# A change to a kernel

A Trainium2 kernel in Tile for eight cores. Each change is traced through the code before it is run; then its result is given, and at the end why.

## The reference

~~~python
import numpy as np
import jax
import jax.numpy as jnp
def _softmax(x, axis=-1):
    return jax.nn.softmax(x, axis=axis)
def _gelu(x):
    return jax.nn.gelu(x, approximate=True)
def _silu(x):
    return jax.nn.silu(x)
def _sigmoid(x):
    return jax.nn.sigmoid(x)
def _layernorm(x, axis=-1, eps=1e-05):
    m = jnp.mean(x, axis=axis, keepdims=True)
    v = jnp.var(x, axis=axis, keepdims=True)
    return (x - m) / jnp.sqrt(v + eps)
def _scatter_add(tgt, idx, src, axis=0):
    return tgt.at[idx].add(src)
def _segment_sum(src, seg, n):
    return jax.ops.segment_sum(src, seg, n)
kernel_name = 'mk_xattn_ffn_d1_seqx_r8_9951dc'
def setup_float32(seed: int=0):
    np.random.seed(seed)
    _w = jnp.asarray
    def _rec_inputs():
        import jax
        import jax.numpy as jnp
        _rk = jax.random.key(0)
        x = -0.000125 + 0.9999 * jax.random.normal(jax.random.fold_in(_rk, 1), (32, 64, 128), jnp.float32)
        _lenS = 64 - jax.random.randint(jax.random.fold_in(_rk, 7), (32,), 0, max(1, 64 // 4) + 1, jnp.int32)
        _lenS2 = 64 - jax.random.randint(jax.random.fold_in(_rk, 8), (32,), 0, max(1, 64 // 4) + 1, jnp.int32)
        _ctx_1024P = jax.random.normal(jax.random.fold_in(_rk, 11), (32, 16, 128), jnp.float32)
        _ctx_1024c = jax.random.dirichlet(jax.random.fold_in(_rk, 511), 0.3 * jnp.ones((16,), jnp.float32), (32, 64))
        _ctx_1024t = jnp.einsum('bsk,bkd->bsd', _ctx_1024c, _ctx_1024P)
        _ctx_1024t = _ctx_1024t * jax.lax.rsqrt(jnp.mean(jnp.square(_ctx_1024t)) + 1e-12) * 0.953939
        ctx_1024 = -1.52775e-05 + 0.999936 * (_ctx_1024t + 0.3 * jax.random.normal(jax.random.fold_in(_rk, 611), (32, 64, 128), jnp.float32))
        return (x, ctx_1024)
    x, ctx_1024 = _rec_inputs()
    def _L0_xattn_setup():
        import jax, jax.numpy as jnp
        import numpy as np
        D_MODEL = 128
        HEAD_SIZE = 128
        CONTEXT_SIZE = 128
        key = jax.random.key(0)
        kq, kk, kv, kwq, kwk, kwv = jax.random.split(key, 6)
        B, S = (32, 128)
        scale = 1.0 / np.sqrt(D_MODEL)
        return {'query': jax.random.normal(kq, (B, S, D_MODEL), dtype=jnp.float32), 'key': jax.random.normal(kk, (B, S, D_MODEL), dtype=jnp.float32), 'value': jax.random.normal(kv, (B, S, D_MODEL), dtype=jnp.float32), 'w_q': jax.random.normal(kwq, (D_MODEL, HEAD_SIZE), dtype=jnp.float32) * scale, 'w_k': jax.random.normal(kwk, (D_MODEL, HEAD_SIZE), dtype=jnp.float32) * scale, 'w_v': jax.random.normal(kwv, (D_MODEL, HEAD_SIZE), dtype=jnp.float32) * scale, 'mask': 1}
    _L0_xattn_all = _L0_xattn_setup()
    _L0_xattn_in = {k: v for k, v in _L0_xattn_all.items() if k in ('w_q', 'w_k', 'w_v')}
    del _L0_xattn_all
    def _L0_ffn_setup():
        import jax, jax.numpy as jnp
        import numpy as np
        D_MODEL = 128
        N_EXPERTS = 8
        TOP_K = 2
        HIDDEN = 4 * D_MODEL
        key = jax.random.key(0)
        ks = jax.random.split(key, 6)
        B, S = (2, 256)
        x = jax.random.normal(ks[0], (B, S, D_MODEL), dtype=jnp.float32)
        shared_w1 = jax.random.normal(ks[1], (HIDDEN, D_MODEL), dtype=jnp.float32) * 0.02
        shared_w2 = jax.random.normal(ks[2], (D_MODEL, HIDDEN), dtype=jnp.float32) * 0.02
        experts_w1 = jax.random.normal(ks[3], (N_EXPERTS, HIDDEN, D_MODEL), dtype=jnp.float32) * 0.02
        experts_w2 = jax.random.normal(ks[4], (N_EXPERTS, D_MODEL, HIDDEN), dtype=jnp.float32) * 0.02
        gate_w = jax.random.normal(ks[5], (N_EXPERTS, D_MODEL), dtype=jnp.float32) * 0.02
        return {'x': x, 'shared_w1': shared_w1, 'shared_w2': shared_w2, 'experts_w1': experts_w1, 'experts_w2': experts_w2, 'gate_w': gate_w}
    _L0_ffn_all = _L0_ffn_setup()
    _L0_ffn_in = {k: v for k, v in _L0_ffn_all.items() if k in ('shared_w1', 'shared_w2', 'experts_w1', 'experts_w2', 'gate_w')}
    del _L0_ffn_all
    return {'x': x, 'ctx_1024': ctx_1024, 'L0_xattn_w_q': _L0_xattn_in['w_q'], 'L0_xattn_w_k': _L0_xattn_in['w_k'], 'L0_xattn_w_v': _L0_xattn_in['w_v'], 'L0_ffn_shared_w1': _L0_ffn_in['shared_w1'], 'L0_ffn_shared_w2': _L0_ffn_in['shared_w2'], 'L0_ffn_experts_w1': _L0_ffn_in['experts_w1'], 'L0_ffn_experts_w2': _L0_ffn_in['experts_w2'], 'L0_ffn_gate_w': _L0_ffn_in['gate_w']}
def reference_float32(x, ctx_1024, L0_xattn_w_q, L0_xattn_w_k, L0_xattn_w_v, L0_ffn_shared_w1, L0_ffn_shared_w2, L0_ffn_experts_w1, L0_ffn_experts_w2, L0_ffn_gate_w):
    import jax
    import jax.numpy as jnp
    def _L0_xattn_ref(query, key, value, w_q, w_k, w_v, mask):
        import jax, jax.numpy as jnp
        import numpy as np
        D_MODEL = 128
        HEAD_SIZE = 128
        CONTEXT_SIZE = 128
        q = jnp.einsum('bsd,dh->bsh', query, w_q)
        k = jnp.einsum('bsd,dh->bsh', key, w_k)
        v = jnp.einsum('bsd,dh->bsh', value, w_v)
        scale = 1.0 / np.sqrt(query.shape[-1]).astype(np.float32)
        scores = jnp.einsum('bqh,bkh->bqk', q, k) * scale
        if mask:
            S = scores.shape[1]
            causal = jnp.tril(jnp.ones((S, S), dtype=bool))
            scores = jnp.where(causal, scores, -jnp.inf)
        attn = jax.nn.softmax(scores, axis=-1)
        out = jnp.einsum('bqk,bkh->bqh', attn, v)
        return out
    def _L0_ffn_ref(x, shared_w1, shared_w2, experts_w1, experts_w2, gate_w):
        import jax, jax.numpy as jnp
        import numpy as np
        D_MODEL = 128
        N_EXPERTS = 8
        TOP_K = 2
        HIDDEN = 4 * D_MODEL
        B, S, D = x.shape
        T = B * S
        x_flat = x.reshape(T, D)
        shared = jnp.einsum('td,dh->th', x_flat, shared_w1.T)
        shared = jnp.einsum('th,hd->td', jax.nn.silu(shared), shared_w2.T)
        gate_logits = x_flat @ gate_w.T
        top_k_gates, top_k_idx = jax.lax.top_k(gate_logits, TOP_K)
        top_k_gates = jax.nn.softmax(top_k_gates, axis=1)
        gates = jnp.zeros((T, N_EXPERTS), dtype=x.dtype)
        gates = gates.at[jnp.arange(T)[:, None], top_k_idx].set(top_k_gates)
        h = jnp.einsum('td,ehd->teh', x_flat, experts_w1)
        expert_out = jnp.einsum('teh,edh->ted', jax.nn.silu(h), experts_w2)
        selected = jnp.einsum('ted,te->td', expert_out, gates)
        return (shared + selected).reshape(B, S, D)
    x = x + _L0_xattn_ref(_layernorm(x, axis=-1), ctx_1024, ctx_1024, L0_xattn_w_q, L0_xattn_w_k, L0_xattn_w_v, 1)
    x = x + _L0_ffn_ref(_layernorm(x, axis=-1), L0_ffn_shared_w1, L0_ffn_shared_w2, L0_ffn_experts_w1, L0_ffn_experts_w2, L0_ffn_gate_w)
    return x
_drawn_inputs = setup_float32
def setup_float32(seed=0):
    import zlib
    import numpy as np
    out = dict(_drawn_inputs(seed))
    spreads = {}
    factors = {}
    for name, (base, spread) in spreads.items():
        noise = np.random.default_rng([zlib.crc32(name.encode()), seed]).standard_normal(out[name].shape)
        drawn = base * np.exp(spread * noise) if base else spread * noise
        out[name] = jnp.asarray(drawn.astype(out[name].dtype))
    for name, factor in factors.items():
        out[name] = (out[name] * factor).astype(out[name].dtype)
    return out
def setup_inputs():
    return {k: jnp.asarray(v).astype(jnp.bfloat16) for k, v in setup_float32(0).items()}
def reference(**inputs):
    out = reference_float32(**{k: v.astype(jnp.float32) for k, v in inputs.items()})
    return jax.tree.map(lambda v: v.astype(jnp.bfloat16), out)
~~~

## The kernel

This version passes the check below.

~~~python
import concourse.bass as bass
from concourse import mybir
from concourse.libnrt import CoreAddress, get_dma_mask_from_physical, logical_to_physical_core_id
BF = mybir.dt.bfloat16
F32 = mybir.dt.float32
U32 = mybir.dt.uint32
ALU = mybir.AluOpType
ACT = mybir.ActivationFunctionType
AX = mybir.AxisListType
ENG = mybir.EngineType
def input_shard_spec():
    eight = ("core_a", "core_b", "hbm")
    return {"x": (eight, None, None), "ctx_1024": (eight, None, None)}
def kernel(tc, ins, outs):
    nc = tc.nc
    P, D, T, E, H, HT = 128, 128, 2, 8, 512, 4
    out = outs[0]
    x_d = ins["x"][:, :, :].rearrange("b s d -> (b s) d").rearrange("(t p) d -> p t d", p=P)
    c_d = ins["ctx_1024"][:, :, :].rearrange("b s d -> (b s) d").rearrange("(t p) d -> p t d", p=P)
    with tc.sbuf_pool(name="sb", bufs=1) as sb, tc.sbuf_pool(name="work", bufs=3) as wk, \
            tc.manual_schedule(engines={ENG.PE, ENG.Activation, ENG.DVE, ENG.Pool, ENG.SP}):
        def t_(shape, dt, name):
            return sb.tile(shape, dt, name=name)
        fps_cm = tc.psum_pool(name="fps", bufs=1)
        fps = fps_cm.__enter__()
        def front(name, shape, dt=F32):
            return fps.tile(shape, dt, name=name, tag="f", bufs=7)
        X = t_([P, T, D], BF, "X")
        cT = t_([P, 1, T * P], BF, "cT")
        wq = t_([P, D], BF, "wq")
        wkk = t_([P, D], BF, "wkk")
        wv = t_([P, D], BF, "wv")
        gw = t_([E, D], BF, "gw")
        w1s = t_([P, 1, H], BF, "w1s")
        w2s = t_([P, HT, D], BF, "w2s")
        w1d = ins["L0_ffn_experts_w1"][:, :, :].rearrange("e h d -> (e h) d")
        w2d = ins["L0_ffn_experts_w2"][:, :, :].rearrange("e d h -> (e d) h")
        G = 4
        w1T = [t_([P, 1, G * H], BF, f"w1T{g}") for g in range(E // G)]
        w2T = [t_([P, HT, G * D], BF, f"w2T{g}") for g in range(E // G)]
        ident = t_([P, P], BF, "ident")
        cen = t_([P, P], BF, "cen")
        mask = t_([P, P], BF, "mask")
        iota = t_([P, E], F32, "iota")
        eps1 = t_([P, 1], F32, "eps1")
        junk = t_([P, 256], BF, "junk")
        NEG = -1e30
        nc.sync.dma_start(out=X[:], in_=x_d)
        nc.sync.dma_start(out=wq[:], in_=ins["L0_xattn_w_q"][:, :])
        nc.sync.dma_start_transpose(out=cT[:], in_=ins["ctx_1024"][:, :, :].rearrange("b s d -> (b s) d"))
        nc.gpsimd.dma_start(out=wkk[:], in_=ins["L0_xattn_w_k"][:, :])
        nc.scalar.preload_act_table_set("natural_log_exp_and_others")
        nc.sync.dma_start_transpose(out=w1s[:], in_=ins["L0_ffn_shared_w1"][:, :])
        nc.sync.dma_start_transpose(out=w1T[0][:], in_=w1d[0:G * H, :])
        nc.sync.dma_start_transpose(out=w2s[:], in_=ins["L0_ffn_shared_w2"][:, :])
        nc.sync.dma_start_transpose(out=w2T[0][:], in_=w2d[0:G * D, :])
        nc.sync.dma_start_transpose(out=w1T[1][:], in_=w1d[G * H:2 * G * H, :])
        nc.sync.dma_start_transpose(out=w2T[1][:], in_=w2d[G * D:2 * G * D, :])
        nc.vector.memset(junk[:], 0.0)
        nc.vector.memset(ident[:], 0.0)
        nc.vector.memset(eps1[:], 1e-5 * D)
        nc.vector.memset(mask[:], 0.0)
        nc.gpsimd.affine_select(out=ident[:], in_=ident[:], compare_op=ALU.not_equal, fill=1.0, base=0, pattern=[[-1, P]], channel_multiplier=1)
        nc.gpsimd.dma_start(out=wv[:], in_=ins["L0_xattn_w_v"][:, :])
        nc.gpsimd.affine_select(out=mask[:], in_=mask[:], compare_op=ALU.is_ge, fill=NEG, base=0, pattern=[[-1, P]], channel_multiplier=1)
        nc.gpsimd.memset(mask[64:128, 0:64], NEG)
        nc.gpsimd.dma_start(out=gw[:], in_=ins["L0_ffn_gate_w"][:, :])
        nc.gpsimd.iota(iota[:], pattern=[[1, E]], base=0, channel_multiplier=0, allow_small_or_imprecise_dtypes=True)
        nc.vector.tensor_scalar_add(cen[:], ident[:], -1.0 / D)
        xtp = front("xtp", [P, T, P], BF)
        dum = fps.tile([P, 512], F32, name="dum", tag="d", bufs=1)
        def spin(n, w=P):
            for _ in range(n):
                nc.tensor.matmul(dum[:, 0:w], lhsT=junk[:, 0:P], rhs=junk[:, 0:w], start=True, stop=True)
        def stats(st, mv, src):
            nc.vector.bn_stats(out=st, in_=src)
            nc.vector.bn_aggr(out=mv, in_=st)
        st1 = t_([P, T, 6], F32, "st1")
        mv1 = t_([P, T, 2], F32, "mv1")
        rs = t_([P, T], F32, "rs")
        lnv = t_([P, T], F32, "lnv")
        wqc = t_([P, P], BF, "wqc")
        xT = t_([P, T, P], BF, "xT")
        qT = t_([P, T, P], BF, "qT")
        kT = t_([P, T, P], BF, "kT")
        V = t_([P, T, P], BF, "V")
        spin(6, 256)
        wqcp = front("wqcp", [P, P])
        ktp = [front(f"ktp{t}", [P, P]) for t in range(T)]
        qtp = [front(f"qtp{t}", [P, P]) for t in range(T)]
        S0 = front("S0", [P, P])
        for t in range(T):
            nc.tensor.transpose(xtp[:, t, :], X[:, t, :], ident[:])
        nc.tensor.matmul(wqcp[:], lhsT=cen[:], rhs=wq[:], start=True, stop=True)
        nc.tensor.matmul(S0[:], lhsT=ident[:], rhs=mask[:], start=True, stop=False)
        for t in range(T):
            nc.vector.bn_stats(out=st1[:, t, :], in_=X[:, t, :])
        nc.vector.tensor_copy(xT[:, 0, :], xtp[:, 0, :])
        for t in range(T):
            nc.vector.bn_aggr(out=mv1[:, t, :], in_=st1[:, t, :])
        nc.scalar.copy(wqc[:], wqcp[:])
        nc.scalar.copy(xT[:, 1, :], xtp[:, 1, :])
        nc.scalar.activation(lnv[:], mv1[:, :, 1], ACT.Ln, bias=eps1[:], scale=float(D))
        S1 = front("S1", [P, P])
        S = [S0, S1]
        vp = front("vp", [P, T, P])
        nc.tensor.matmul(ktp[0][:], lhsT=wkk[:], rhs=cT[:, 0, 0:P], start=True, stop=True)
        nc.tensor.matmul(qtp[0][:], lhsT=wqc[:], rhs=xT[:, 0, :], start=True, stop=True)
        nc.tensor.matmul(ktp[1][:], lhsT=wkk[:], rhs=cT[:, 0, P:2 * P], start=True, stop=True)
        nc.tensor.matmul(qtp[1][:], lhsT=wqc[:], rhs=xT[:, 1, :], start=True, stop=True)
        for t in range(T):
            nc.vector.tensor_copy(kT[:, t, :], ktp[t][:])
            nc.scalar.copy(qT[:, t, :], qtp[t][:])
            if t == 0:
                nc.scalar.activation(rs[:], lnv[:], ACT.Exp, scale=-0.5)
        nrs = t_([P, T], F32, "nrs")
        nc.vector.tensor_scalar_mul(nrs[:], rs[:], -1.0)
        nc.tensor.matmul(S0[:], lhsT=qT[:, 0, :], rhs=kT[:, 0, :], start=False, stop=True)
        nc.tensor.matmul(S1[:], lhsT=ident[:], rhs=mask[:], start=True, stop=False)
        nc.tensor.matmul(S1[:], lhsT=qT[:, 1, :], rhs=kT[:, 1, :], start=False, stop=True)
        for t in range(T):
            nc.tensor.matmul(vp[:, t, :], lhsT=cT[:, 0, t * P:(t + 1) * P], rhs=wv[:], start=True, stop=True)
        spin(5)
        nmr = t_([P, T], F32, "nmr")
        pr = t_([P, T, P], BF, "pr")
        sm = t_([P, T], F32, "sm")
        low = t_([P, P], F32, "low")
        for t in range(T):
            nc.vector.tensor_scalar(low[:], S[t][:], nrs[:, t:t + 1], 3e38, ALU.mult, ALU.min, accum_out=nmr[:, t:t + 1])
        nc.scalar.activation(pr[:, 0, :], S[0][:], ACT.Exp, bias=nmr[:, 0:1], scale=rs[:, 0:1], accum_out=sm[:, 0:1])
        nc.scalar.copy(V[:], vp[:])
        nc.scalar.activation(pr[:, 1, :], S[1][:], ACT.Exp, bias=nmr[:, 1:2], scale=rs[:, 1:2], accum_out=sm[:, 1:2])
        ri = t_([P, T], F32, "ri")
        smb = t_([P, 1], BF, "smb")
        e2 = t_([P, 1], F32, "e2")
        dg = t_([P, P], BF, "dg")
        pT = t_([P, T, P], BF, "pT")
        x2 = t_([P, T, P], F32, "x2")
        st2 = t_([P, T, 6], F32, "st2")
        mv2 = t_([P, T, 2], F32, "mv2")
        r2 = t_([P, T], F32, "r2")
        xn = t_([P, T, P], BF, "xn")
        xnT = t_([P, T, P], BF, "xnT")
        ptp = [front(f"ptp{t}", [P, P], BF) for t in range(T)]
        op1 = front("op1", [P, P])
        gwp = front("gwp", [P, E], BF)
        z0 = front("z0", [P, P])
        gT = t_([P, E], BF, "gT")
        nc.tensor.transpose(ptp[0][:], pr[:, 0, :], ident[:])
        nc.vector.tensor_scalar_mul(dg[:], ident[:], sm[:, 0:1])
        nc.vector.tensor_copy(pT[:, 0, :], ptp[0][:])
        nc.tensor.transpose(gwp[:], gw[:], ident[0:E, 0:E])
        nc.scalar.copy(gT[:], gwp[:])
        spin(1)
        nc.tensor.matmul(z0[:], lhsT=dg[:], rhs=X[:, 0, :], start=True, stop=False)
        spin(1)
        nc.tensor.matmul(z0[:], lhsT=pT[:, 0, :], rhs=V[:, 0, :], start=False, stop=True)
        nc.tensor.transpose(ptp[1][:], pr[:, 1, :], ident[:])
        nc.scalar.copy(pT[:, 1, :], ptp[1][:])
        nc.vector.tensor_copy(smb[:], sm[:, 0:1])
        nc.vector.tensor_scalar(e2[:], smb[:], smb[:], 1e-5, ALU.mult, ALU.mult)
        nc.vector.reciprocal(ri[:, 0:1], smb[:])
        spin(5)
        nc.tensor.matmul(op1[:], lhsT=pT[:, 1, :], rhs=V[:, 1, :], start=True, stop=True)
        spin(7)
        fps_cm.__exit__(None, None, None)
        stats(st2[:, 0, :], mv2[:, 0, :], z0[:])
        nc.vector.reciprocal(ri[:, 1:2], sm[:, 1:2])
        nc.vector.tensor_scalar_mul(x2[:, 0, :], z0[:], ri[:, 0:1])
        nc.vector.scalar_tensor_tensor(x2[:, 1, :], op1[:], ri[:, 1:2], X[:, 1, :], ALU.mult, ALU.add)
        mhalf = t_([P, 1], F32, "mhalf")
        ve = t_([P, 1], F32, "ve")
        nc.gpsimd.memset(mhalf[:], -0.5)
        nc.scalar.activation(lnv[:, 0:1], mv2[:, 0, 1:2], ACT.Ln, bias=e2[:])
        nc.scalar.activation(r2[:, 0:1], lnv[:, 0:1], ACT.Exp, scale=-0.5)
        nc.scalar.preload_act_table_set("silu_and_others")
        nc.vector.tensor_scalar(xn[:, 0, :], z0[:], mv2[:, 0, 0:1], r2[:, 0:1], ALU.subtract, ALU.mult)
        nc.vector.bn_stats(out=st2[:, 1, :], in_=x2[:, 1, :])
        nc.vector.bn_aggr(out=mv2[:, 1, :], in_=st2[:, 1, :])
        nc.vector.tensor_scalar_add(ve[:], mv2[:, 1, 1:2], 1e-5)
        nc.gpsimd.tensor_tensor(r2[:, 1:2], ve[:], mhalf[:], op=ALU.pow)
        every = [t_([P // 2, 8, 2, D], BF, f"every{t}") for t in range(T)]
        with tc.psum_pool(name="ps", bufs=1) as ps:
            def big(name, shape, dt=F32):
                return ps.tile(shape, dt, name=name, tag="h", bufs=3)
            def small(name, shape, dt=F32):
                return ps.tile(shape, dt, name=name, tag="a", bufs=2)
            xnp0 = small("xnp0", [P, P], BF)
            nc.tensor.transpose(xnp0[:], xn[:, 0, :], ident[:])
            h_of = {i: big(f"h{i}", [P, 2, HT, P]) for i in range(2)}
            for k in range(HT):
                nc.tensor.matmul(h_of[1][:, 1, k, :], lhsT=junk[:, 0:P], rhs=junk[:, 0:P], start=True, stop=True)
            nc.vector.tensor_copy(xnT[:, 0, :], xnp0[:])
            nc.vector.tensor_scalar(xn[:, 1, :], x2[:, 1, :], mv2[:, 1, 0:1], r2[:, 1:2], ALU.subtract, ALU.mult)
            lgp = [None, None]
            def logits(t):
                lgp[t] = small(f"lgp{t}", [P, E])
                nc.tensor.matmul(lgp[t][:], lhsT=xnT[:, t, :], rhs=gT[:], start=True, stop=True)
            m8 = t_([P, T, 8], F32, "m8")
            i8 = t_([P, T, 8], U32, "i8")
            idf = t_([P, T, 2], F32, "idf")
            df = t_([P, T], F32, "df")
            th = t_([P, T], F32, "th")
            ga = t_([P, T, 2, E], F32, "ga")
            gs = t_([P, T, E], F32, "gs")
            gd = t_([P, T, E], F32, "gd")
            gates = t_([P, T, E], F32, "gates")
            lg = t_([P, T, E], F32, "lg")
            def route_lg(t):
                nc.vector.tensor_copy(lg[:, t, :], lgp[t][:])
            def route_a(t):
                nc.vector.tensor_tensor(df[:, t:t + 1], m8[:, t, 0:1], m8[:, t, 1:2], op=ALU.subtract)
                nc.vector.max_index(i8[:, t, :], m8[:, t, :], lg[:, t, :])
            def route_hot(t):
                eng = nc.vector if t == 0 else nc.gpsimd
                eng.tensor_copy(idf[:, t, :], i8[:, t, 0:2])
                for k in range(2):
                    eng.tensor_scalar(ga[:, t, k, :], iota[:], idf[:, t, k:k + 1], 0.5, ALU.is_equal, ALU.mult)
                eng.tensor_add(gs[:, t, :], ga[:, t, 0, :], ga[:, t, 1, :])
                eng.tensor_sub(gd[:, t, :], ga[:, t, 0, :], ga[:, t, 1, :])
            def route_act(t):
                nc.scalar.activation(th[:, t:t + 1], df[:, t:t + 1], ACT.Tanh, scale=0.5)
            def route_b(t):
                nc.vector.scalar_tensor_tensor(gates[:, t, :], gd[:, t, :], th[:, t:t + 1], gs[:, t, :], ALU.mult, ALU.add)
            groups = [[(0, -1)], [(0, 0), (0, 1)], [(0, 2), (0, 3)], [(1, -1), (1, 0)], [(1, 1), (1, 2)],
                      [(1, 3), (0, 4)], [(0, 5), (1, 5)], [(0, 6), (1, 4)], [(0, 7), (1, 6)], [(1, 7)]]
            acc = t_([P, T, D], F32, "acc")
            y = [t_([P, D], BF, f"y{t}") for t in range(T)]
            s_of, o_of = {}, {}
            n = len(groups)
            def up(i, only=None):
                if i not in h_of:
                    h_of[i] = big(f"h{i}", [P, 2, HT, P])
                h = h_of[i]
                for j, (t, e) in enumerate(groups[i]):
                    if only is not None and j != only:
                        continue
                    for k in range(HT):
                        if e < 0:
                            w = w1s[:, 0, k * P:(k + 1) * P]
                        else:
                            o = (e % G) * H + k * P
                            w = w1T[e // G][:, 0, o:o + P]
                        nc.tensor.matmul(h[:, j, k, :], lhsT=w, rhs=xnT[:, t, :], start=True, stop=True)
            def silu(i):
                m = len(groups[i])
                s = wk.tile([P, 2, HT, P], BF, name=f"s{i}", tag="s")
                nc.scalar.activation(s[:, 0:m], h_of[i][:, 0:m], ACT.Silu)
                s_of[i] = s
            def down(i):
                m = len(groups[i])
                if i == n - 2:
                    o = [big(f"o{i}a", [P, D])[:], small(f"o{i}b", [P, D])[:]]
                elif i == n - 1:
                    o = [big(f"o{i}", [P, D])[:]]
                else:
                    ot = small(f"o{i}", [P, 2, D])
                    o = [ot[:, j, :] for j in range(m)]
                for j, (t, e) in enumerate(groups[i]):
                    for k in range(HT):
                        if e < 0:
                            w = w2s[:, k, :]
                        else:
                            w = w2T[e // G][:, k, (e % G) * D:(e % G + 1) * D]
                        nc.tensor.matmul(o[j], lhsT=s_of[i][:, j, k, :], rhs=w, start=(k == 0), stop=(k == HT - 1))
                o_of[i] = o
            def fold(i, only=None):
                for j, (t, e) in enumerate(groups[i]):
                    if only is not None and j != only:
                        continue
                    o = o_of[i][j]
                    a = acc[:, t, :]
                    if e < 0:
                        nc.vector.tensor_add(a, o, x2[:, t, :])
                    else:
                        nc.vector.scalar_tensor_tensor(y[t][:] if e == E - 1 else a, o, gates[:, t, e:e + 1], a, ALU.mult, ALU.add)
            xnp1 = small("xnp1", [P, P], BF)
            seen = t_([P, 1], F32, "seen")
            up(0)
            silu(0)
            up(1)
            silu(1)
            logits(0)
            route_lg(0)
            up(2, 0)
            nc.tensor.transpose(xnp1[:], xn[:, 1, :], ident[:])
            up(2, 1)
            nc.vector.max(m8[:, 0, :], lg[:, 0, :])
            nc.vector.tensor_copy(xnT[:, 1, :], xnp1[:])
            route_a(0)
            route_act(0)
            silu(2)
            down(0)
            logits(1)
            route_lg(1)
            route_hot(0)
            fold(0)
            route_b(0)
            for i in range(n):
                if i > 0:
                    down(i)
                if i + 3 < n:
                    up(i + 3)
                    if i + 3 != 4:
                        silu(i + 3)
                if i == 3:
                    route_b(1)
                if i == n - 1:
                    nc.vector.tensor_copy(seen[:], o_of[i][0][:, 0:1])
                if i == 1:
                    nc.vector.max(m8[:, 1, :], lg[:, 1, :])
                    fold(i, 0)
                    route_a(1)
                    route_hot(1)
                    fold(i, 1)
                    route_act(1)
                    silu(4)
                elif i > 1:
                    fold(i)
            out_v = out[:, :, :].rearrange("b s d -> (b s) d").rearrange("(r t a b) d -> t a r (b d)", r=8, t=T, b=2)
            with tc.collective(replica_groups=[list(range(8))], shared_outs=[e[:] for e in every], sems=T) as cc:
                for arm in tc.SwitchCoreId([ENG.Pool, ENG.SP], n=128):
                    me = arm.logical % 8
                    here = int(arm) % 128
                    there = logical_to_physical_core_id(arm.logical - me, arm.node_id_4)
                    to = CoreAddress.from_physical(there)
                    mask_ = get_dma_mask_from_physical(here, there)
                    for t in range(T):
                        pieces = [([y[t][p:p + 1, :]], [bass.Dst(every[t][p // 2:p // 2 + 1, me, p % 2, :], rid=to.rid, pnc=to.pnc, write_sem=cc.sems[t].sem)]) for p in range(P)]
                        cc.remote_dma_fused([bass.RemoteDMATransfer(dma_engine_mask=mask_, pieces=pieces)])
                    if me == 0:
                        n_in = sum(get_dma_mask_from_physical(logical_to_physical_core_id(arm.logical + r, arm.node_id_4), here).bit_count() for r in range(8))
                        for t in range(T):
                            cc.wait_inc(cc.sems[t], n_in, acquire=[every[t][:]])
                            nc.sync.dma_start(out=out_v[t], in_=every[t][:].rearrange("a r b d -> a r (b d)"))
~~~

## The check

Each version is built for the chip and then run in the instruction-level simulator with its race detector on. The run must end, and the outputs must be finite and agree with the reference within bounds. A version can fail by a data race, a semaphore race, a deadlock, NaN or inf, wrong values, a read of memory that it has not written, or a refusal by the build. The simulator fills memory that was never written with NaN and refuses most reads of bytes that still belong to an earlier tile. Tile gives a tile its slot at its first write; tiles of one tag take their slots in the order in which the code first writes them, while other ready work may be reordered; a deadlock over slots is found when the kernel is built. The race detector takes semaphore waits and drains, with what follows from them, as order. Queue order serves between TensorE's matmuls and transposes, except in the row-tile case below; on another engine it does not order a compute instruction's write after an earlier compute instruction's read, whatever the distance. It also counts as data races, when nothing orders them, two engines on one PSUM bank and 32-partition quadrant, reads included; two matmuls from different row tiles of one tiling mode into one bank and quadrant; and two Pool instructions in which different Q7 cores both read or both write the same 16 partitions, the cores being counted from each operand's start partition. A wait on an engine's compute instruction covers its earlier compute instructions. Most reads of SBUF or PSUM bytes last written under another tensor's name are refused, padding included.

## Change 1, to the kernel above

~~~diff
--- before.py
+++ after.py
@@ -179,7 +179,7 @@
         nc.vector.bn_aggr(out=mv2[:, 1, :], in_=st2[:, 1, :])
         nc.vector.tensor_scalar_add(ve[:], mv2[:, 1, 1:2], 1e-5)
         nc.gpsimd.tensor_tensor(r2[:, 1:2], ve[:], mhalf[:], op=ALU.pow)
-        every = [t_([P // 2, 8, 2, D], BF, f"every{t}") for t in range(T)]
+        every = [[t_([P // 2, 4, 2, D], BF, f"every{t}{g}") for g in range(2)] for t in range(T)]
         with tc.psum_pool(name="ps", bufs=1) as ps:
             def big(name, shape, dt=F32):
                 return ps.tile(shape, dt, name=name, tag="h", bufs=3)
@@ -317,19 +317,23 @@
                     silu(4)
                 elif i > 1:
                     fold(i)
-            out_v = out[:, :, :].rearrange("b s d -> (b s) d").rearrange("(r t a b) d -> t a r (b d)", r=8, t=T, b=2)
-            with tc.collective(replica_groups=[list(range(8))], shared_outs=[e[:] for e in every], sems=T) as cc:
+            out_v = out[:, :, :].rearrange("b s d -> (b s) d").rearrange("(g r t a b) d -> t g a r (b d)", g=2, r=4, t=T, b=2)
+            with tc.collective(replica_groups=[list(range(8))], shared_outs=[e[:] for es in every for e in es], sems=2 * T) as cc:
                 for arm in tc.SwitchCoreId([ENG.Pool, ENG.SP], n=128):
                     me = arm.logical % 8
                     here = int(arm) % 128
-                    there = logical_to_physical_core_id(arm.logical - me, arm.node_id_4)
-                    to = CoreAddress.from_physical(there)
-                    mask_ = get_dma_mask_from_physical(here, there)
+                    def core(r):
+                        return logical_to_physical_core_id(arm.logical - me + r, arm.node_id_4)
+                    to = CoreAddress.from_physical(core(0))
+                    engines = get_dma_mask_from_physical(here, core(0))
+                    g = me // 4
                     for t in range(T):
-                        pieces = [([y[t][p:p + 1, :]], [bass.Dst(every[t][p // 2:p // 2 + 1, me, p % 2, :], rid=to.rid, pnc=to.pnc, write_sem=cc.sems[t].sem)]) for p in range(P)]
-                        cc.remote_dma_fused([bass.RemoteDMATransfer(dma_engine_mask=mask_, pieces=pieces)])
+                        sem = cc.sems[2 * t + g].sem
+                        pieces = [([y[t][p:p + 1, :]], [bass.Dst(every[t][g][p // 2:p // 2 + 1, me % 4, p % 2, :], rid=to.rid, pnc=to.pnc, write_sem=sem)]) for p in range(P)]
+                        cc.remote_dma_fused([bass.RemoteDMATransfer(dma_engine_mask=engines, pieces=pieces)])
                     if me == 0:
-                        n_in = sum(get_dma_mask_from_physical(logical_to_physical_core_id(arm.logical + r, arm.node_id_4), here).bit_count() for r in range(8))
                         for t in range(T):
-                            cc.wait_inc(cc.sems[t], n_in, acquire=[every[t][:]])
-                            nc.sync.dma_start(out=out_v[t], in_=every[t][:].rearrange("a r b d -> a r (b d)"))
+                            for g in range(2):
+                                n_in = sum(get_dma_mask_from_physical(core(4 * g + r), here).bit_count() for r in range(4))
+                                cc.wait_inc(cc.sems[2 * t + g], n_in, acquire=[every[t][g][:]])
+                                nc.sync.dma_start(out=out_v[t, g], in_=every[t][g][:].rearrange("a r b d -> a r (b d)"))
~~~

### Trace

**Step 1. The diff in order.**
- Hunk 1: `every` goes from two tiles `[64, 8, 2, 128]` BF to a two-by-two list of `[64, 4, 2, 128]` BF, named `every00`, `every01`, `every10`, `every11`, in pool `sb` (bufs=1).
- Hunk 2a: `out_v` splits the sender axis into `g=2, r=4`; `shared_outs` lists four tiles; `sems` goes from 2 to 4.
- Hunk 2b: a helper `core(r)` replaces the direct id calls; `mask_` becomes `engines`; `g = me // 4` selects tile and semaphore.
- Hunk 2c: the destination becomes `every[t][g][p // 2:p // 2 + 1, me % 4, p % 2, :]` with `sem = cc.sems[2 * t + g].sem`.
- Hunk 2d: core 0 waits on four semaphores with a per-group `n_in` and issues four output DMAs.
- PSUM, its tags and all compute engines are untouched.

**Step 2. Tiles and space.** Before: 8·2·128·2 = 4096 bytes per partition, twice, 8192. After: 4·2·128·2 = 2048 bytes, four times, 8192. There is no growth. The four names differ, so with bufs=1 no two tiles share a slot. The comprehension's `g` and `t` are local to it and do not touch the enclosing names; the capital `G` used by the expert weights is a different name.

**Step 3. Output view.** `out` flattens to 32·64 = 2048 rows. In `(g r t a b)` with g=2, r=4, t=2, b=2, a = 2048/32 = 64. The row is g·1024 + r·256 + t·128 + 2a + b.
- Core `me` holds batches 4·me to 4·me+3, which is rows 256·me onward. With me = 4g + r, that is g·1024 + r·256.
- The load view `(t p) d` puts local row t·128 + p on partition p of tile t, and p = 2a + b.

Core 0, t=0, p=0: a=0, b=0, row 0. Core 5, t=1, p=77: g=1, slot 1, a=38, b=1, row 1024+256+128+77 = 1485, and 5·256+128+77 = 1485. Core 7, t=1, p=127: 1024+768+128+127 = 2047. The mapping agrees in all three cases.

**Step 4. Shapes of the output DMA.** `out_v[t, g]` is `[64, 4, 256]`. `every[t][g][:].rearrange("a r b d -> a r (b d)")` merges adjacent 2 and 128 into 256, giving `[64, 4, 256]`. On the SBUF side dim 0 is the partition and the rest stays in one row, as the Trainium skill's SBUF page requires. Each run is 512 bytes and 64·4 = 256 runs make one DMA, far below the 65,535-per-engine limit. The dtype is BF on both sides, so no cast on the SP queue is asked for.

**Step 5. Is each read byte written?** Core 0 reads all of `every[t][g]`. Index `p // 2` runs 0..63 and `p % 2` 0..1 over 128 pieces, and `me % 4` runs 0..3 over the four senders of a group. That is 64·2·4 rows of 128 elements, each named once, the whole tile. Cores 0 and 4 both use slot 0, but of different tiles: g=0 against g=1. Nothing is overwritten and nothing remains NaN.

**Step 6. Semaphore numbering.** A sender increments `2 * t + g`. Core 2 uses 0 for t=0 and 2 for t=1; core 6 uses 1 and 3. Core 0 waits on `cc.sems[2 * t + g]` in the order 0, 1, 2, 3, with `acquire` naming the same `every[t][g]`. All indices are under `sems=2 * T` = 4.

**Step 7. Are the counts reachable and exact?** Each sender issues one transfer per t with `dma_engine_mask=engines`, `engines = get_dma_mask_from_physical(here, core(0))`. The old wait summed the bits of that mask, computed from sender to core 0, over eight senders. The new one sums `get_dma_mask_from_physical(core(4 * g + r), here)` for r in 0..3. For me = 0, `core(4g + r)` is the physical id of logical `arm.logical + 4g + r`, and `here` is the receiver.
- g=0 covers senders 0 to 3, exactly those with `me // 4 == 0`.
- g=1 covers 4 to 7.

If each mask had k bits, the count would be 4k per semaphore instead of 8k, with half the senders on it. The wait is for the full sum, so no subset of increments can meet it early. Could another transfer fill the count? The t=1 transfers use semaphores 2 and 3, so none is shared.

**Step 8. Python scoping in the arm.** `core` closes over `me` and `arm`, and is called only within the same trip of the arm loop, so late binding reads current values. The inner `for g in range(2)` rebinds `g` in the me == 0 arm, after the send loop has finished using it; the next arm sets `g = me // 4` again. `n_in` is computed inside the loop before the wait that uses it. `logical_to_physical_core_id` still receives a logical id and `arm.node_id_4`.

**Step 9. A tile that core 0's arm does not write.** In the old code the me == 0 arm sent into both tiles it later read. Now it sends only into `every[t][0]` and reads `every[t][1]`, filled solely by cores 4 to 7. Does that read have a traced writer? Both group tiles are in `shared_outs=[e[:] for es in every for e in es]`, and each read follows `cc.wait_inc(..., acquire=[every[t][g][:]])`. The builder's code for these calls is not printed. By the names and by the old arrangement, where seven eighths of the tile also came only from other cores, `acquire` is what publishes remote bytes to the reading DMA. The simulated bytes are written under the same tensor's name. This remains the one dependence on unseen lines.

**Step 10. Ordering of the four DMAs.** Each output DMA follows its own group wait, and that wait acquires the tile it reads. The destinations are disjoint row sets of `out` (Step 3), so no order among them is needed. The reads of `y[t]` by the remote transfers keep their form and their place. Waits move from two to four, and every one has its senders; no sender waits on anything that core 0 does after these waits, so no cycle is formed.

**Step 11. Remote writes against crossbar transposes.** The Trainium skill's page on debugging hangs warns against transposes in flight with remote writes. The transposed loads fill weights and `cT`, consumed by the matmuls from which every `y[t]` derives. The last weights, `w2T[1]`, are read by `down` for experts 4 to 7, which for each `t` precede that `t`'s final fold, so a core's transposes have landed before it sends. Cores may skew, but the data writes all lead into core 0, and its own data write goes to itself after its transposes. The traffic pattern is unaltered by the split.

**Step 12. Weighing.** Shapes, row mapping, coverage, counts and semaphore indices all close by arithmetic. The riskiest new access is the read of `every[t][1]` by core 0, which its own arm never writes; `cc.wait_inc(cc.sems[2 * t + g], n_in, acquire=[every[t][g][:]])` closes it, with the builder's internals as the residual doubt. A refusal there would be a G or H outcome. The forecast is that the version passes.

Verdict before the run: it passes the check (chance of passing: 90 in 100).

### Result

The version passed the check.

## Why change 1 passed

A near version gave wrong values:

~~~text
AssertionError: relative error 1.321754e+00 > 2e-2
assert 1.32175393908604 < 0.02
~~~

From that version to this one (the hunks that bear on the fault; one other is left out):

~~~diff
--- before.py
+++ after.py
@@ -318,18 +318,22 @@
                 elif i > 1:
                     fold(i)
-            out_v = out[:, :, :].rearrange("b s d -> (b s) d").rearrange("(r t a b) d -> t a r (b d)", r=8, t=T, b=2)
-            with tc.collective(replica_groups=[list(range(8))], shared_outs=[e[:] for e in every], sems=T) as cc:
+            out_v = out[:, :, :].rearrange("b s d -> (b s) d").rearrange("(g r t a b) d -> t g a r (b d)", g=2, r=4, t=T, b=2)
+            with tc.collective(replica_groups=[list(range(8))], shared_outs=[e[:] for es in every for e in es], sems=2 * T) as cc:
                 for arm in tc.SwitchCoreId([ENG.Pool, ENG.SP], n=128):
                     me = arm.logical % 8
                     here = int(arm) % 128
-                    there = logical_to_physical_core_id(arm.logical - me, arm.node_id_4)
-                    to = CoreAddress.from_physical(there)
-                    mask_ = get_dma_mask_from_physical(here, there)
+                    def core(r):
+                        return logical_to_physical_core_id(arm.logical - me + r, arm.node_id_4)
+                    to = CoreAddress.from_physical(core(0))
+                    engines = get_dma_mask_from_physical(here, core(0))
+                    g = me // 4
                     for t in range(T):
-                        pieces = [([y[t][p*64:p*64 + 64, :]], [bass.Dst(every[t][:, me, p, :], rid=to.rid, pnc=to.pnc, write_sem=cc.sems[t].sem)]) for p in range(2)]
-                        cc.remote_dma_fused([bass.RemoteDMATransfer(dma_engine_mask=mask_, pieces=pieces)])
+                        sem = cc.sems[2 * t + g].sem
+                        pieces = [([y[t][p:p + 1, :]], [bass.Dst(every[t][g][p // 2:p // 2 + 1, me % 4, p % 2, :], rid=to.rid, pnc=to.pnc, write_sem=sem)]) for p in range(P)]
+                        cc.remote_dma_fused([bass.RemoteDMATransfer(dma_engine_mask=engines, pieces=pieces)])
                     if me == 0:
-                        n_in = sum(get_dma_mask_from_physical(logical_to_physical_core_id(arm.logical + r, arm.node_id_4), here).bit_count() for r in range(8))
                         for t in range(T):
-                            cc.wait_inc(cc.sems[t], n_in, acquire=[every[t][:]])
-                            nc.sync.dma_start(out=out_v[t], in_=every[t][:].rearrange("a r b d -> a r (b d)"))
+                            for g in range(2):
+                                n_in = sum(get_dma_mask_from_physical(core(4 * g + r), here).bit_count() for r in range(4))
+                                cc.wait_inc(cc.sems[2 * t + g], n_in, acquire=[every[t][g][:]])
+                                nc.sync.dma_start(out=out_v[t, g], in_=every[t][g][:].rearrange("a r b d -> a r (b d)"))
~~~

The easiest thing to break is the pairing of a row's partition with its place in the shared tile. The view in `out_v` sends element `[a, r, b]` of tile `t` to local row t·128 + 2a + b, so partition p of `y[t]` must land at a = p // 2, b = p % 2. The destination `every[t][g][p // 2:p // 2 + 1, me % 4, p % 2, :]` does that, one piece per row.

The near version sent halves: `y[t][p*64:p*64 + 64, :]` into `every[t][:, me, p, :]`. Local row 64p + a then came out at 2a + p: row 1 at 2, row 64 at 1. Only rows 0 and 127 of each 128 stayed. Every byte was still written and counted, so no race or NaN arose, only `relative error 1.321754e+00 > 2e-2`. Its `out_v` had the same `(t a b)` order, and the kernel above passes with that very `out_v`, so of the lines that differ the pieces line makes the fault. The rule comes from the code's own views.

The split is also sound. Cores 0 to 3 raise `cc.sems[2 * t]`, cores 4 to 7 `cc.sems[2 * t + 1]`, and `n_in` sums the masks of those same four senders, `core(4 * g + r)`. `wait_inc` itself holds no engine; `acquire=[every[t][g][:]]` makes the matching output DMA wait for the count.

On a chip. No chip run of this version is shown, and a pass in the simulator leaves that open.

The trace in hindsight. The forecast was right. Step 3 decided it: it took p = 2a + b from both views and checked rows 0, 1485 and 2047, all of which recount correctly; row 1485 (p = 77) is one that the half-split form would misplace. Step 5 closed coverage and Step 7 the sender sets. Step 9 rested on unprinted builder code when it read `acquire` as what orders the remote bytes before the DMA. The pass and the settled behaviour of `wait_inc` confirm it: the later read of the acquired buffer waits for the count, while the call executes nothing. Step 12 ranked that read riskiest, whereas the near version broke at the row pairing that Step 3 had closed.

To carry over. When a remote send's pieces or a shared tile's layout change, put one interior row through the source partition, the destination index and the output view, since an end row such as 0 or 127 can match under a wrong pairing too.
